# A change to a kernel

A Trainium2 kernel in Tile for eight cores. Each change is traced through the code before it is run; then its result is given, and at the end why.

## The inputs

From the reference program:

~~~python
kernel_name = 'mk_adj_resnorm_d1_adj_r2_ecdd06'
_drawn_inputs = setup_float32
def setup_float32(seed: int=0):
    np.random.seed(seed)
    _w = jnp.asarray
    def _rec_inputs():
        import jax
        import jax.numpy as jnp
        _gk = jax.random.key(0)
        x = 7.22e-05 + 1 * jax.random.normal(jax.random.fold_in(_gk, 1), (4096, 512), jnp.float32)
        _w = (1.0 + jnp.arange(4096, dtype=jnp.float32)) ** (-0.5)
        _w = _w / _w.mean()
        _pij = jnp.clip(0.000488281 * _w[:, None] * _w[None, :], 0.0, 1.0)
        _a = jax.random.uniform(jax.random.fold_in(_gk, 2), (4096, 4096)) < _pij
        _af = _a.astype(jnp.float32)
        adj = _af
        return (x, adj)
    x, adj = _rec_inputs()
    def _L0_gnn_setup():
        import jax, jax.numpy as jnp
        import numpy as np
        N = 4096
        D = 512
        key = jax.random.key(0)
        ks = jax.random.split(key, 13)
        w_scale = 1.0 / np.sqrt(D)
        inp = {'query': jax.random.normal(ks[0], (N, D), dtype=jnp.float32), 'key': jax.random.normal(ks[1], (N, D), dtype=jnp.float32), 'value': jax.random.normal(ks[2], (N, D), dtype=jnp.float32), 'adj_matrix': jax.random.randint(ks[3], (N, N), 0, 2).astype(jnp.float32), 'Wq': jax.random.normal(ks[4], (D, D), dtype=jnp.float32) * w_scale, 'bq': jax.random.normal(ks[5], (D,), dtype=jnp.float32) * 0.01, 'Wk': jax.random.normal(ks[6], (D, D), dtype=jnp.float32) * w_scale, 'bk': jax.random.normal(ks[7], (D,), dtype=jnp.float32) * 0.01, 'Wv': jax.random.normal(ks[8], (D, D), dtype=jnp.float32) * w_scale, 'bv': jax.random.normal(ks[9], (D,), dtype=jnp.float32) * 0.01, 'Wm': jax.random.normal(ks[10], (D, D), dtype=jnp.float32) * w_scale, 'bm': jax.random.normal(ks[11], (D,), dtype=jnp.float32) * 0.01}
        return inp
    _L0_gnn_all = _L0_gnn_setup()
    _L0_gnn_in = {k: v for k, v in _L0_gnn_all.items() if k in ('key', 'value', 'Wq', 'bq', 'Wk', 'bk', 'Wv', 'bv', 'Wm', 'bm')}
    del _L0_gnn_all
    return {'x': x, 'adj': adj, 'L0_gnn_key': _L0_gnn_in['key'], 'L0_gnn_value': _L0_gnn_in['value'], 'L0_gnn_Wq': _L0_gnn_in['Wq'], 'L0_gnn_bq': _L0_gnn_in['bq'], 'L0_gnn_Wk': _L0_gnn_in['Wk'], 'L0_gnn_bk': _L0_gnn_in['bk'], 'L0_gnn_Wv': _L0_gnn_in['Wv'], 'L0_gnn_bv': _L0_gnn_in['bv'], 'L0_gnn_Wm': _L0_gnn_in['Wm'], 'L0_gnn_bm': _L0_gnn_in['bm']}
def setup_float32(seed=0):
    import zlib
    import numpy as np
    out = dict(_drawn_inputs(seed))
    spreads = {}
    factors = {'L0_gnn_bq': 61.364, 'L0_gnn_bk': 64.0, 'L0_gnn_bv': 6.99, 'L0_gnn_bm': 6.509}
    for name, (base, spread) in spreads.items():
        noise = np.random.default_rng([zlib.crc32(name.encode()), seed]).standard_normal(out[name].shape)
        drawn = base * np.exp(spread * noise) if base else spread * noise
        out[name] = jnp.asarray(drawn.astype(out[name].dtype))
    for name, factor in factors.items():
        out[name] = (out[name] * factor).astype(out[name].dtype)
    return out
def setup_inputs():
    return {k: jnp.asarray(v).astype(jnp.bfloat16) for k, v in setup_float32(0).items()}
~~~

## The kernel

This version passes the check below.

~~~python
import concourse.bass as bass
import concourse.tile as tile
from concourse import mybir
from concourse.masks import make_identity
BF = mybir.dt.bfloat16
F32 = mybir.dt.float32
ACT = mybir.ActivationFunctionType
ALU = mybir.AluOpType
ENG = mybir.EngineType
N_CORES = 8
PEN = 1.0e9
NEG_SCALE = -1.0 / 64.0
def input_shard_spec():
    r = ("core_a", "core_b", "hbm")
    return {
        "x": (r, None),
        "adj": (r, None),
        "L0_gnn_Wk": (None, r),
        "L0_gnn_Wm": (r, None),
        "L0_gnn_bm": (r,),
    }
def kernel(tc: tile.TileContext, ins: dict, outs: list) -> None:
    nc = tc.nc
    out = outs[0]
    groups = [list(range(N_CORES))]
    x, adj = ins["x"], ins["adj"]
    key, value = ins["L0_gnn_key"], ins["L0_gnn_value"]
    def after(a, b):
        tc.add_manual_dep(
            a.ins, b.ins.name,
            mybir.DependencyInfo(mybir.DependencyClass.Sync, mybir.DependencyReason.DATA),
            reason="issue order")
    with tc.sbuf_pool(name="cst", bufs=1) as cst, tc.sbuf_pool(
        name="big", bufs=1
    ) as big, tc.sbuf_pool(name="wk2", bufs=2) as wk2, tc.sbuf_pool(
        name="wkt", bufs=8
    ) as wkt, tc.psum_pool(
        name="psS", bufs=2
    ) as psS, tc.psum_pool(name="psT", bufs=2) as psT, tc.psum_pool(
        name="psO", bufs=2
    ) as psO, tc.manual_schedule(engines={ENG.PE, ENG.SP, ENG.Activation}):
        def bcast(dst, src, stream, repeat="R p f -> S p R f"):
            with tc.collective(replica_groups=groups, shared_outs=[dst], sems=1, stream=stream) as cc:
                inc = cc.remote_dma_broadcast_einops(dst, src, remote_sem=cc.sems[0], repeat=repeat)
                cc.wait_inc(cc.sems[0], inc, acquire=[dst])
        def pTb():
            return psT.tile([128, 8, 128], BF, name="pTb")
        def pO():
            return psO.tile([128, 512], F32, name="pO")
        wq = cst.tile([128, 4, 512], BF, name="wq", tag="wq")
        wk = cst.tile([128, 4, 65], BF, name="wk")
        wv = cst.tile([128, 4, 512], BF, name="wv")
        wm = cst.tile([64, 512], BF, name="wm")
        x_sb = cst.tile([128, 4, 512], BF, name="x_sb")
        key_sb = cst.tile([128, 4, 512], BF, name="key_sb", tag="key")
        val_sb = cst.tile([128, 4, 512], BF, name="val_sb")
        bq = cst.tile([128, 4], BF, name="bq")
        bv = cst.tile([128, 4], BF, name="bv")
        bm = cst.tile([1, 64], BF, name="bm")
        adj_sb = [big.tile([128, 4096], BF, name=f"adj{i}") for i in range(4)]
        nc.scalar.dma_start(out=wq[:], in_=ins["L0_gnn_Wq"].rearrange("(p k) d -> p k d", k=4))
        nc.sync.dma_start(out=wk[:, :, 0:64], in_=ins["L0_gnn_Wk"].rearrange("(p k) d -> p k d", k=4))
        nc.scalar.dma_start(out=wk[:, :, 64:65], in_=ins["L0_gnn_bk"].rearrange("(p k o) -> p k o", k=4, o=1))
        pid = nc.sync.partition_id()
        nc.sync.dma_start(out=key_sb[:], in_=key.rearrange("(c r p) d -> r p c d", r=8, p=128)[bass.ds(pid, 1)].rearrange("o p c d -> (o p) c d"))
        nc.sync.dma_start(out=x_sb[:], in_=x.rearrange("(b p) d -> p b d", p=128))
        nc.scalar.dma_start(out=bq[:], in_=ins["L0_gnn_bq"].rearrange("(p k) -> p k", k=4))
        ident = cst.tile([128, 128], BF, name="ident")
        make_identity(nc, ident[:])
        warm = wk2.tile([128, 1024], BF, name="warm", tag="ab")
        nc.vector.memset(warm[:], 0.0)
        wsm = cst.tile([128, 1], F32, name="wsm")
        nc.scalar.activation(wsm[:], warm[:, 0:1], ACT.Exp)
        one1 = cst.tile([1, 128], BF, name="one1")
        nc.vector.memset(one1[:], 1.0)
        mhalf = cst.tile([128, 1], F32, name="mhalf")
        nc.vector.memset(mhalf[:], -0.5)
        A_mine = cst.tile([128, 5, 64], BF, name="A_mine")
        nc.vector.memset(A_mine[:, 4, :], 0.0)
        W2_mine = cst.tile([128, 5, 64], BF, name="W2_mine")
        nc.vector.memset(W2_mine[:, 4, :], 0.0)
        A_all = cst.tile([128, 5, 8, 64], BF, name="A_all")
        W2_all = cst.tile([128, 8, 5, 64], BF, name="W2_all")
        pw_ = psS.tile([128, 1024], F32, name="pwarm", tag="pS")
        def keep_warm(n):
            for _ in range(n):
                nc.tensor.matmul(pw_[:, 0:512], lhsT=warm[:, 0:128], rhs=warm[:, 0:512], start=True, stop=True)
        keep_warm(8)
        u = cst.tile([128, 4], BF, name="u")
        pa = pO()
        pav = pa[:, 0:260].rearrange("p (a f) -> p a f", a=4)
        for a in range(4):
            for k in range(4):
                nc.tensor.matmul(pav[:, a, :], lhsT=wq[:, k, a * 128:(a + 1) * 128], rhs=wk[:, k, :], start=k == 0, stop=k == 3)
        for k in range(4):
            nc.tensor.matmul(pa[0:1, 260:324], lhsT=bq[:, k:k + 1], rhs=wk[:, k, 0:64], start=k == 0, stop=k == 3)
        eA = nc.vector.tensor_copy(A_mine[:, 0:4, :], pav[:, :, 0:64])
        nc.vector.tensor_copy(A_mine[0:1, 4, :], pa[0:1, 260:324])
        nc.vector.tensor_copy(u[:].rearrange("p (a o) -> p a o", o=1), pav[:, :, 64:65])
        bcast(A_all[:], A_mine[:], "A", "R p a f -> S p a R f")
        kT_all = [big.tile([128, 8, 4, 128], BF, name=f"kT{c}") for c in range(4)]
        v_all = [big.tile([128, 8, 512], BF, name=f"v{c}") for c in range(4)]
        kTm = [cst.tile([128, 4, 128], BF, name=f"kTm{c}") for c in range(4)]
        def key_bcast(c):
            bcast(kT_all[c][:].rearrange("p r a b -> p r (a b)"), kTm[c][:].rearrange("p a b -> p (a b)"), f"k{c}")
        def key_T(cc):
            p = pTb()
            for j, c in enumerate(cc):
                for d in range(4):
                    nc.tensor.transpose(p[:, j * 4 + d, :], key_sb[:, c, d * 128:(d + 1) * 128], ident[:])
            r = []
            for j, c in enumerate(cc):
                if c < 2:
                    r.append(nc.vector.tensor_copy(kTm[c][:], p[:, j * 4:(j + 1) * 4, :]))
                else:
                    r.append(nc.scalar.activation(kTm[c][:], p[:, j * 4:(j + 1) * 4, :], ACT.Copy))
            return r
        def adj_load(c, gate, nts=(0, 1)):
            for nt in nts:
                d = nc.sync.dma_start(out=adj_sb[nt][:, c * 1024:(c + 1) * 1024], in_=adj[nt * 128:(nt + 1) * 128, c * 1024:(c + 1) * 1024])
                if gate is not None:
                    after(d, gate)
        keep_warm(4)
        eK0 = key_T([0])[0]
        keep_warm(5)
        key_bcast(0)
        adj_load(0, eK0)
        xT = [wk2.tile([128, 2, 512], BF, name="xT", tag="PT") for _ in range(2)]
        for hh in range(2):
            p = pTb()
            for d in range(2):
                for b in range(4):
                    nc.tensor.transpose(p[:, d * 4 + b, :], x_sb[:, b, (2 * hh + d) * 128:(2 * hh + d + 1) * 128], ident[:])
            if hh == 0:
                nc.vector.tensor_copy(xT[hh][:].rearrange("p a b -> p (a b)"), p[:].rearrange("p a b -> p (a b)"))
            else:
                nc.scalar.activation(xT[hh][:].rearrange("p a b -> p (a b)"), p[:].rearrange("p a b -> p (a b)"), ACT.Copy)
        keep_warm(2)
        eK1 = key_T([1])[0]
        key_bcast(1)
        adj_load(1, eK1)
        nc.sync.dma_start(out=wm[:], in_=ins["L0_gnn_Wm"][:, :])
        nc.sync.dma_start(out=bv[:], in_=ins["L0_gnn_bv"].rearrange("(p k) -> p k", k=4))
        nc.sync.dma_start(out=bm[:], in_=ins["L0_gnn_bm"][None, :])
        nc.sync.dma_start(out=wv[:], in_=ins["L0_gnn_Wv"].rearrange("(p k) d -> p k d", k=4))
        dval = nc.sync.dma_start(out=val_sb[:], in_=value.rearrange("(c r p) d -> r p c d", r=8, p=128)[bass.ds(pid, 1)].rearrange("o p c d -> (o p) c d"))
        c_sb = cst.tile([128, 4], F32, name="c_sb")
        g0 = cst.tile([128, 4], F32, name="g0")
        pc = pO()
        for nt in range(4):
            for a in range(4):
                nc.tensor.matmul(pc[:, nt:nt + 1], lhsT=xT[a // 2][:, a % 2, nt * 128:(nt + 1) * 128], rhs=u[:, a:a + 1], start=a == 0, stop=False)
            for k in range(4):
                nc.tensor.matmul(pc[:, nt:nt + 1], lhsT=bq[:, k:k + 1].to_broadcast([128, 128]), rhs=wk[:, k, 64:65], start=False, stop=k == 3)
        nc.vector.tensor_scalar(c_sb[:], pc[:, 0:4], NEG_SCALE, None, op0=ALU.mult)
        keep_warm(2)
        pg = pO()
        for g in range(4):
            nc.tensor.matmul(pg[:, g:g + 1], lhsT=A_all[0:1, 4, 2 * g:2 * g + 2, :].rearrange("p r f -> p (r f)"), rhs=one1[0:1, 0:1], start=True, stop=True)
        nc.vector.tensor_scalar(g0[:], pg[:, 0:4], NEG_SCALE, None, op0=ALU.mult)
        GT = [cst.tile([128, 4, 256], BF, name=f"GT{h}") for h in range(2)]
        def G_step(h):
            for g in range(4):
                p = pO() if g < 2 else psT.tile([128, 512], F32, name="pG", tag="pTb")
                for a in range(4):
                    nc.tensor.matmul(p[:, 0:256], lhsT=A_all[:, a, 2 * g:2 * g + 2, :].rearrange("p r f -> p (r f)"),
                                     rhs=xT[a // 2][:, a % 2, h * 256:(h + 1) * 256], start=a == 0, stop=a == 3)
                nc.scalar.activation(GT[h][:, g, :], p[:, 0:256], ACT.Identity, bias=g0[:, g:g + 1], scale=NEG_SCALE)
        wmT = cst.tile([128, 4, 64], BF, name="wmT")
        valT = cst.tile([128, 4, 4, 128], BF, name="valT", tag="wq")
        v_mine = cst.tile([128, 4, 512], BF, name="v_mine", tag="key")
        def wm_T():
            p = pTb()
            for k in range(4):
                nc.tensor.transpose(p[:, k, 0:64], wm[:, k::4], ident[0:64, 0:64])
            nc.scalar.activation(wmT[:], p[:, 0:4, 0:64], ACT.Copy)
        def w2_prep():
            pw = pO()
            pwv = pw[:, 0:256].rearrange("p (a f) -> p a f", a=4)
            for d in range(4):
                for k in range(4):
                    nc.tensor.matmul(pwv[:, d, :], lhsT=wv[:, k, d * 128:(d + 1) * 128], rhs=wmT[:, k, :], start=k == 0, stop=k == 3)
            for k in range(4):
                nc.tensor.matmul(pw[0:1, 256:320], lhsT=bv[:, k:k + 1], rhs=wmT[:, k, :], start=k == 0, stop=False)
            nc.tensor.matmul(pw[0:1, 256:320], lhsT=one1[0:1, 0:1], rhs=bm[:], start=False, stop=True)
            nc.scalar.activation(W2_mine[0:1, 4, :], pw[0:1, 256:320], ACT.Copy)
            e = nc.scalar.activation(W2_mine[:, 0:4, :], pwv, ACT.Copy)
            bcast(W2_all[:].rearrange("p r a b -> p r (a b)"), W2_mine[:].rearrange("p a b -> p (a b)"), "W2")
            return e
        def val_T(cc):
            p = pTb()
            for j, c in enumerate(cc):
                for d in range(4):
                    nc.tensor.transpose(p[:, j * 4 + d, :], val_sb[:, c, d * 128:(d + 1) * 128], ident[:])
            nc.scalar.activation(valT[:, cc[0]:cc[0] + len(cc)], p[:, 0:4 * len(cc), :].rearrange("p (c d) m -> p c d m", d=4), ACT.Copy)
        def v_prep(c):
            p = pO()
            for d in range(4):
                nc.tensor.matmul(p[:].rearrange("p (r f) -> p r f", r=8), lhsT=valT[:, c, d, :], rhs=W2_all[:, :, d, :], start=d == 0, stop=False)
            nc.tensor.matmul(p[:].rearrange("p (r f) -> p r f", r=8), lhsT=one1[:], rhs=W2_all[0:1, :, 4, :], start=False, stop=True)
            e = nc.scalar.activation(v_mine[:, c, :], p[:], ACT.Copy)
            bcast(v_all[c][:], v_mine[:, c, :], f"v{c}")
            return e
        out_r = out.rearrange("(r b p) d -> b p r d", r=8, p=128)
        P_t, nm_t, s_t, t_t, PT_t, O_t = {}, {}, {}, {}, {}, {}
        def S_step(nt, kc):
            p = psS.tile([128, 1024], F32, name="pS")
            for j in range(2):
                for d in range(4):
                    nc.tensor.matmul(
                        p[:, j * 512:(j + 1) * 512].rearrange("p (r m) -> p r m", r=4),
                        lhsT=GT[nt // 2][:, d, (nt % 2) * 128:(nt % 2 + 1) * 128],
                        rhs=kT_all[kc][:, 4 * j:4 * j + 4, d, :], start=d == 0, stop=d == 3)
            t = wkt.tile([128, 1024], F32, name="t")
            t_t[nt, kc] = t
            nc.vector.scalar_tensor_tensor(
                out=t[:], in0=p[:], scalar=c_sb[:, nt:nt + 1], in1=adj_sb[nt][:, kc * 1024:(kc + 1) * 1024], op0=ALU.add, op1=ALU.mult)
        def A_step(nt, kc):
            t = t_t[nt, kc]
            ab = wk2.tile([128, 1024], F32, name="ab")
            nc.scalar.activation(ab[:], t[:], ACT.Abs)
            nc.vector.tensor_scalar(ab[:], ab[:], 1e-5, PEN, op0=ALU.is_lt, op1=ALU.mult)
            nm = cst.tile([128, 1], F32, name=f"nm{kc}_{nt}")
            nc.vector.tensor_tensor_reduce(
                out=t[:], in0=t[:], in1=ab[:], scale=1.0, scalar=3.0e38 if kc == 0 else nm_t[nt][:],
                op0=ALU.add, op1=ALU.min, accum_out=nm[:])
            nm_t[nt] = nm
            if kc == 0:
                s_t[nt] = cst.tile([128, 4], F32, name=f"s{nt}")
        def E_step(nt, q):
            P = wkt.tile([128, 1024], BF, name="P")
            P_t[nt, q] = P
            nc.scalar.activation(P[:], t_t[nt, q][:], ACT.Exp, bias=nm_t[nt][:], scale=-1.0, accum_out=s_t[nt][:, q:q + 1])
        def T_step(nt, kc):
            p = pTb()
            for b in range(8):
                nc.tensor.transpose(p[:, b, :], P_t[nt, kc][:, b * 128:(b + 1) * 128], ident[:])
            PT = wk2.tile([128, 8, 128], BF, name="PT")
            PT_t[nt, kc] = PT
            nc.scalar.activation(PT[:].rearrange("p a b -> p (a b)"), p[:].rearrange("p a b -> p (a b)"), ACT.Copy)
        def MM_step(nt, kc):
            tail = nt == 3
            if kc == 0:
                if tail:
                    p = psS.tile([128, 1024], F32, name="pO3", tag="pS")
                    O_t[nt] = [(slice(0, 256), p[:, 0:256]), (slice(256, 512), p[:, 512:768])]
                else:
                    p = pO()
                    O_t[nt] = [(slice(0, 512), p[:])]
            order = [(b, h) for b in range(8) for h in O_t[nt]]
            if kc == 3:
                order = [(b, h) for h in O_t[nt] for b in range(8)]
            for b, (cs, ps) in order:
                nc.tensor.matmul(ps, lhsT=PT_t[nt, kc][:, b, :], rhs=v_all[kc][:, b, cs], start=(kc == 0 and b == 0), stop=(kc == 3 and b == 7))
            if kc == 3:
                s = wk2.tile([128, 1], F32, name="s")
                nc.vector.tensor_reduce(s[:], s_t[nt][:], axis=mybir.AxisListType.X, op=ALU.add)
                ri = wk2.tile([128, 1], F32, name="ri")
                nc.vector.reciprocal(ri[:], s[:])
                y = wk2.tile([128, 512], F32, name="y")
                st = cst.tile([128, len(O_t[nt]), 6], F32, name=f"st{nt}")
                for i, (cs, ps) in enumerate(O_t[nt]):
                    nc.vector.scalar_tensor_tensor(out=y[:, cs], in0=ps, scalar=ri[:], in1=x_sb[:, nt, cs], op0=ALU.mult, op1=ALU.add)
                    nc.vector.bn_stats(st[:, i, :], y[:, cs])
                mv = wk2.tile([128, 2], F32, name="mv")
                nc.vector.bn_aggr(mv[:], st[:])
                ve = wk2.tile([128, 1], F32, name="ve")
                nc.vector.tensor_scalar(ve[:], mv[:, 1:2], 1e-5, None, op0=ALU.add)
                rs = wk2.tile([128, 1], F32, name="rs")
                nc.gpsimd.tensor_tensor(rs[:], ve[:], mhalf[:], op=ALU.pow)
                o = wk2.tile([128, 512], BF, name="o")
                nc.vector.tensor_scalar(o[:], y[:], mv[:, 0:1], rs[:], op0=ALU.subtract, op1=ALU.mult)
                ob = big.tile([128, 8, 512], BF, name="ob", tag=f"adj{nt}")
                bcast(ob[:], o[:], f"o{nt}")
                nc.sync.dma_start(out=out_r[nt], in_=ob[:])
        G_step(0)
        S_step(0, 0)
        A_step(0, 0)
        S_step(1, 0)
        eK2 = key_T([2])[0]
        key_bcast(2)
        adj_load(2, eK2)
        A_step(1, 0)
        S_step(0, 1)
        wm_T()
        A_step(0, 1)
        S_step(1, 1)
        eW2 = w2_prep()
        eK3 = key_T([3])[0]
        key_bcast(3)
        adj_load(3, eK3)
        val_T([0, 1])
        A_step(1, 1)
        val_T([2, 3])
        S_step(0, 2)
        A_step(0, 2)
        S_step(1, 2)
        G_step(1)
        A_step(1, 2)
        v_prep(0)
        S_step(0, 3)
        A_step(0, 3)
        eV1 = v_prep(1)
        adj_load(0, eV1, (2,))
        adj_load(1, eV1, (2,))
        eV2 = v_prep(2)
        adj_load(2, eV2, (2,))
        adj_load(3, eV2, (2,))
        eV3 = v_prep(3)
        S_step(1, 3)
        for c in range(4):
            adj_load(c, eV3, (3,))
        seq = [(nt, c) for nt in range(4) for c in range(4)]
        E_step(0, 0)
        A_step(1, 3)
        E_step(0, 1)
        for j in range(17):
            if j < 16:
                nt, c = seq[j]
                if nt < 2:
                    S_step(nt + 2, c)
                T_step(nt, c)
                if nt < 2:
                    A_step(nt + 2, c)
                if j + 2 < 16:
                    E_step(*seq[j + 2])
            if j > 0:
                MM_step(*seq[j - 1])
~~~

## The check

Each version is built for the chip and then run in the instruction-level simulator with its race detector on. The run must end, and the outputs must be finite and agree with the reference within bounds. A version can fail by a data race, a semaphore race, a deadlock, NaN or inf, wrong values, a read of memory that it has not written, or a refusal by the build. The simulator fills memory that was never written with NaN and refuses most reads of bytes that still belong to an earlier tile. Tile gives a tile its slot at its first write; tiles of one tag take their slots in the order in which the code first writes them, while other ready work may be reordered; a deadlock over slots is found when the kernel is built.

## Change 1, to the kernel above

~~~diff
--- before.py
+++ after.py
@@ -1,6 +1,7 @@
 import concourse.bass as bass
 import concourse.tile as tile
 from concourse import mybir
+from concourse.libnrt import ArmIdentity, get_dma_mask_from_physical
 from concourse.masks import make_identity
 BF = mybir.dt.bfloat16
 F32 = mybir.dt.float32
@@ -10,6 +11,10 @@
 N_CORES = 8
 PEN = 1.0e9
 NEG_SCALE = -1.0 / 64.0
+def chip_ranks(arm):
+    base = int(arm) - int(arm) % N_CORES
+    cores = [ArmIdentity(base + p, n=128) for p in range(N_CORES)]
+    return {c.logical % N_CORES: c.pa for c in cores}
 def input_shard_spec():
     r = ("core_a", "core_b", "hbm")
     return {
@@ -43,6 +48,18 @@
             with tc.collective(replica_groups=groups, shared_outs=[dst], sems=1, stream=stream) as cc:
                 inc = cc.remote_dma_broadcast_einops(dst, src, remote_sem=cc.sems[0], repeat=repeat)
                 cc.wait_inc(cc.sems[0], inc, acquire=[dst])
+        def gather_rank0(dst, src, stream, home):
+            with tc.collective(replica_groups=groups, shared_outs=[dst[:]], sems=1, stream=stream) as cc:
+                for arm in tc.SwitchCoreId([ENG.Pool, ENG.SP], n=128):
+                    cores = chip_ranks(arm)
+                    mine = arm.logical % N_CORES
+                    masks = {r: get_dma_mask_from_physical(pa.phys, cores[0].phys) for r, pa in cores.items()}
+                    cc.remote_dma(
+                        dst[:, mine, :], src[:], remote_sem=cc.sems[0],
+                        pid=cores[0].pnc, routing_id=cores[0].rid, dma_engine_mask=masks[mine])
+                    if mine == 0:
+                        cc.wait_inc(cc.sems[0], sum(bin(m).count("1") for m in masks.values()), acquire=[dst[:]])
+                        nc.sync.dma_start(out=home, in_=dst[:])
         def pTb():
             return psT.tile([128, 8, 128], BF, name="pTb")
         def pO():
@@ -242,8 +259,8 @@
             tail = nt == 3
             if kc == 0:
                 if tail:
-                    p = psS.tile([128, 1024], F32, name="pO3", tag="pS")
-                    O_t[nt] = [(slice(0, 256), p[:, 0:256]), (slice(256, 512), p[:, 512:768])]
+                    ps2 = [psS.tile([128, 1024], F32, name="pO3", tag="pS") for _ in range(2)]
+                    O_t[nt] = [(slice(256 * i, 256 * i + 256), ps2[i][:, 0:256]) for i in range(2)]
                 else:
                     p = pO()
                     O_t[nt] = [(slice(0, 512), p[:])]
@@ -271,8 +288,7 @@
                 o = wk2.tile([128, 512], BF, name="o")
                 nc.vector.tensor_scalar(o[:], y[:], mv[:, 0:1], rs[:], op0=ALU.subtract, op1=ALU.mult)
                 ob = big.tile([128, 8, 512], BF, name="ob", tag=f"adj{nt}")
-                bcast(ob[:], o[:], f"o{nt}")
-                nc.sync.dma_start(out=out_r[nt], in_=ob[:])
+                gather_rank0(ob, o, f"o{nt}", out_r[nt])
         G_step(0)
         S_step(0, 0)
         A_step(0, 0)
~~~

### Trace

1. The diff, in order.
   - Imports: `ArmIdentity` and `get_dma_mask_from_physical` are added.
   - `chip_ranks(arm)`: a Python table from logical rank 0..7 to a physical address record. No device memory.
   - `gather_rank0(dst, src, stream, home)`: one collective, one semaphore `cc.sems[0]`, a per-core switch on Pool and SP, one remote DMA per core into slice `mine` of rank 0's `dst`, and a wait plus the store to `home` in the rank 0 arm.
   - `MM_step` tail: one two-bank `pO3` tile becomes two tiles of tag `pS`, columns 0:256 of each.
   - Output: `bcast` and the unconditional `nc.sync.dma_start(out=out_r[nt], ...)` become `gather_rank0(ob, o, f"o{nt}", out_r[nt])`.

2. `chip_ranks`. For arm 3, base = 3 - 3 = 0, so physical 0..7 are listed. For arm 13, base = 13 - 5 = 8, so 8..15. For arm 127, base = 120. Keys are `c.logical % N_CORES`. If logical numbering permutes within the chip, the eight keys are still 0..7, each once. `cores[0]` is then logical rank 0 of the arm's own chip. `mine = arm.logical % N_CORES` uses the same numbering. The constructor lines of `ArmIdentity` are not printed.

3. Shapes of the remote DMA. `dst` is the tile `ob` of shape [128, 8, 512] in BF16, so `dst[:, mine, :]` is [128, 512]. `src[:]` is `o`, [128, 512] BF16. Rank 0 writes slice 0, rank 4 slice 4, rank 7 slice 7. The slices are 1024 bytes per partition, disjoint, and together cover all 8192 bytes. The store reads [128, 8, 512] into `out_r[nt]`, whose order is `b p r d` indexed by b, giving [128, 8, 512]. Row r*512 + nt*128 + p receives rank r's block nt, as the broadcast's `R` axis placed it. The placement agrees if logical rank is the rank of the `x` shard, and both names are used that way.

4. Semaphore count. Does the wait cover every sender? Sender r uses `masks[r]`, computed from its own physical core to rank 0. The wait is `sum(bin(m).count("1") for m in masks.values())`, over all eight, the self-send included. The Trainium skill's DMA page says that each participating engine's last descriptor posts a strongly ordered +1 after that engine's data. With one +1 per masked engine, the sum is reached only when every engine of all eight senders has landed. No partial value is awaited, so arrivals from different ranks cannot be mistaken for each other. The ordinary local rule of a total of 16 would clash with a smaller mask, but this call passes an explicit engine mask and the printed lines fix no 16 for it. The count is consistent on its face; the increment per masked engine is not printed.

5. Semaphore reuse. Streams `o0`..`o3` are distinct and each collective asks for its own `sems=1`. On ranks 1..7 nobody increments `cc.sems[0]` and nobody waits on it. On rank 0 the sum is waited for once. In the 128 arms the rank 0 branch is traced 16 times, but one core takes one arm, and a chip's core takes exactly the one for its own identity. No second wait is executed on the same core.

6. Remote write against earlier readers. `ob` has tag `adj{nt}` with `bufs=1`, so its slot is that of `adj_sb[nt]`, 8192 bytes, both sizes equal. For nt = 0, the last reader of `adj_sb[0]` is the `scalar_tensor_tensor` of `S_step(0, 3)`, well before `MM_step(0, 3)` at j = 4. For nt = 3, the last is `S_step(3, 3)` at j = 7, while the gather is at j = 16. Locally this is far behind, but a fast sender could reach a slow rank 0. What holds it is the `shared_outs=[dst[:]]` of the collective, the same declaration under which the old broadcast wrote into peers' `ob`. Rank 0 must still make the tile ready, and the declaration stands outside the switch, so every rank executes it. That closes the ordering as far as the printed lines go.

7. Source reuse. `o` is in `wk2` with two slots. `o` of nt = 2 overwrites that of nt = 0, so it must follow the remote read of nt = 0. Ranks 1..7 no longer have a receive wait that would cover this. The remote DMA names `src[:]` as an operand, so Tile records the read and the release of the slot depends on it. The removed wait on peers' arrivals was never the guard for the local source.

8. Removed waits. On ranks 1..7 the wait for `ob` and the store both vanish. Does anything there read `ob`? Only the store did, and it is inside `if mine == 0`. No unwritten read arises on those ranks.

9. Deadlock. Rank 0's wait holds the switch on Pool or SP until the slowest rank sends. All `adj_load` calls on SP are traced before the loop, so no load stands behind it. Pool also runs the `pow` of the next `nt`; rank 0's next block is delayed, yet no other rank needs rank 0's data any more. Ranks 1..7 need rank 0's readiness for the next `ob`, which depends on `adj` readers, not on the gather's end. Even if that signal queued behind rank 0's wait, the sends of the current block do not depend on the next block. No cycle forms.

10. Tail PSUM. `psS` has 2 slots of 4096 bytes, two banks each: four banks, plus two for `psT` and two for `psO`, eight in all. At j = 13, `MM_step(3, 0)` first writes `ps2[0]` and then `ps2[1]` in the b = 0 trips. The previous `pS` users, `S_step(2, 3)` and `S_step(3, 3)`, end by j = 7 and their vector reads release both slots. No `pS` tile follows, so holding both to the end starves nobody.

11. Accumulation there. Each half has its own bank: 256 fp32 is 1024 bytes. `start` is at kc = 0, b = 0 and `stop` at kc = 3, b = 7, once per half. The Trainium skill's PSUM page says the first matmul clears bits over its whole bank; the other half is in another bank, so its partial sum survives. At kc = 3 the order finishes half 0 first; VectorE reads that bank while TensorE writes the other tile's. `st3` still has length 2.

12. Output coverage. `out` is now stored only by rank 0; the other seven never write theirs. Does the check read those? The old store was made by all cores, with the complete result in each `out`. The check says only that the outputs must be finite and agree, and the line that chooses the core whose `out` is read is not printed. If all eight were read, NaN would show on seven. This remains the chief open risk.

13. Weighing. Slots, banks, shapes, slices and the awaited sum agree, and no certain fault was found. The riskiest new access is the seven remote writes into rank 0's `ob`, closed before by `shared_outs=[dst[:]]` and after by `cc.wait_inc(..., acquire=[dst[:]])`. Behind that stand the unwritten `out` on ranks 1..7 and the unseen mask increments. The forecast is a pass, with moderate confidence.

Verdict before the run: it passes the check (chance of passing: 64 in 100).

### Result

The version passed the check.

## Why change 1 passed

A near version read memory that it had not written, or went out of bounds:

~~~text
concourse.bass_interp.WorkerFailure: Worker process crashed during simulation: 2 (exit code 1), 3 (exit code 1), 4 (exit code 1), 5 (exit code 1), 6 (exit code 1), 7 (exit code 1), 8 (exit code 1)
Worker 2 raised RuntimeError: Attempt to read data for sbuf tensor ob_837 (id: 114) accessed memory that's potentially conflicting with
- adj0_127 (line 76, id: 16)
(The other workers' errors are in this exception's `raised`, and on stderr.)
~~~

From that version to this one:

~~~diff
--- before.py
+++ after.py
@@ -49,7 +49,7 @@
                 inc = cc.remote_dma_broadcast_einops(dst, src, remote_sem=cc.sems[0], repeat=repeat)
                 cc.wait_inc(cc.sems[0], inc, acquire=[dst])
-        def gather_rank0(dst, src, stream):
+        def gather_rank0(dst, src, stream, home):
             with tc.collective(replica_groups=groups, shared_outs=[dst[:]], sems=1, stream=stream) as cc:
-                for arm in tc.SwitchCoreId([ENG.Pool], n=128):
+                for arm in tc.SwitchCoreId([ENG.Pool, ENG.SP], n=128):
                     cores = chip_ranks(arm)
                     mine = arm.logical % N_CORES
@@ -60,4 +60,5 @@
                     if mine == 0:
                         cc.wait_inc(cc.sems[0], sum(bin(m).count("1") for m in masks.values()), acquire=[dst[:]])
+                        nc.sync.dma_start(out=home, in_=dst[:])
         def pTb():
             return psT.tile([128, 8, 128], BF, name="pTb")
@@ -288,6 +289,5 @@
                 nc.vector.tensor_scalar(o[:], y[:], mv[:, 0:1], rs[:], op0=ALU.subtract, op1=ALU.mult)
                 ob = big.tile([128, 8, 512], BF, name="ob", tag=f"adj{nt}")
-                gather_rank0(ob, o, f"o{nt}")
-                nc.sync.dma_start(out=out_r[nt], in_=ob[:])
+                gather_rank0(ob, o, f"o{nt}", out_r[nt])
         G_step(0)
         S_step(0, 0)
~~~

The easiest place to break is who reads `ob`. Every core's `cc.remote_dma(dst[:, mine, :], ...)` is addressed to `cores[0]`, so only rank 0's `ob` is filled. On ranks 1..7 nothing writes `ob`, whose tag `adj{nt}` gives it the bytes of `adj_sb[nt]`.

The near version kept `nc.sync.dma_start(out=out_r[nt], in_=ob[:])` after the call, on every core. Workers 2 to 8 crashed. The one error printed, worker 2's, is a read of `ob_837` that conflicts with `adj0_127`: the `nt` = 0 store reading bytes still owned by the adjacency tile. Worker 1 is not listed, likely rank 0. The deciding rule, a refusal to read bytes of an earlier tile, comes from the check and the message.

This version puts `nc.sync.dma_start(out=home, in_=dst[:])` under `if mine == 0:` and adds `ENG.SP` to the switch, so only the filled core reads. There the store waits, because `cc.wait_inc(..., acquire=[dst[:]])` makes later accesses of `dst` wait for the summed mask bits of all eight senders. The tail halves are also sound: each has its own tile and banks.

The trace in hindsight. Step 8 decided it: the store was the only reader of `ob`, and it is inside `if mine == 0`. Step 9 is false in "Rank 0's wait holds the switch on Pool or SP": `cc.wait_inc` executes nothing and holds no engine; only the store of `dst` on SP and the end of the kernel wait for the count, so the wait does not hold up the next `pow` on Pool. Step 10 is false in "The previous `pS` users, `S_step(2, 3)` and `S_step(3, 3)`": they are `S_step(3, 2)` at j = 6 and `S_step(3, 3)` at j = 7. Step 5 is false in "On ranks 1..7 nobody increments `cc.sems[0]` and nobody waits on it": no sender does, but where arms announce different totals the join pads the smaller ones up to the largest, and the end of the kernel waits for every announced count. None of these changes the outcome. Steps 2, 4 and 12 leaned on unprinted lines: the identities, the increment per masked engine, and which core's `out` is read. The pass settles these for the simulator; a chip was not run.

To carry over. When a broadcast into every core's tile becomes a gather into one core, check that each later read of that tile is confined to the core that receives the data and depends on the full count of all senders.
